# A change to a kernel

A Trainium2 kernel in raw Bass. Each change is traced through the code before it is run; then its result is given, and at the end why.

## The inputs

From the reference program:

~~~python
kernel_name = 'mk_gnn_preln_d1_gnn_r32_da4fb7'
~~~

The reference program's inputs, by name, type and shape:

~~~text
x: float32 [50000, 160]
src: int32 [50000]
dst: int32 [50000]
edge_attr_32: float32 [50000, 32]
node_vec1: float32 [50000, 1]
L0_gnn_W1: float32 [64, 8, 64]
L0_gnn_W2: float32 [32, 8, 64]
L0_gnn_W3: float32 [64, 8, 32]
L0_gnn_W4: float32 [32, 8, 32]
L0_gnn_Wm: float32 [160, 160]
L0_gnn_bm: float32 [160]
L0_gnn_Wu: float32 [320, 160]
L0_gnn_bu: float32 [160]
~~~

## The kernel

This version passes the check below. Parts that the changes do not touch are left out, as marked.

~~~python
import concourse.bass as bass
from concourse import mybir
from contextlib import ExitStack
F32 = mybir.dt.float32
BF16 = mybir.dt.bfloat16
I32 = mybir.dt.int32
ALU = mybir.AluOpType
ACT = mybir.ActivationFunctionType
N = 50000
S0, V0 = 64, 32
D = S0 + 3 * V0
EB = 8
DE = EB + 3 * EB
EPS = 1e-5
P = 128
G = 4
T = -(-N // (P * G)) * G
NB = T // G
NPAD = P * T
# ... lines 20 to 44 stand in the diff
        self.slot = u % RING
        self.par = u % 2
        self.turn = i * (UNROLL // RING) + u // RING
def after(k, n):
# ... lines 49 to 64 stand in the diff
        def sb(name, shape, dt):
            return ctx.enter_context(nc.sbuf_tensor(name, shape, dt))
        def sem(name):
            return ctx.enter_context(nc.semaphore(name))
        h_dram = nc.dram_tensor("h_dram", (NPAD, D), F32, kind="Internal").ap()
        et_dram = nc.dram_tensor("et_dram", (NB * 3 * DE, W), BF16, kind="Internal").ap()
        ident = sb("ident", [P, P], F32)
# ... lines 72 to 81 stand in the diff
        wma = sb("wma", [P, D], F32)
        wmb = sb("wmb", [P, D], F32)
        wmta = sb("wmta", [P, 2, P], F32)
        wmtb = sb("wmtb", [P, 2, P], F32)
        wub = sb("wub", [P, 2, D], F32)
        wfa = sb("wfa", [P, D], F32)
        wfb = sb("wfb", [P, D], F32)
        wta = sb("wta", [P, D], F32)
        wtb = sb("wtb", [P, D], F32)
        perm_a = sb("perm_a", [P, D], F32)
        perm_b = sb("perm_b", [V0, D], F32)
        src_i = sb("src_i", [P, NB, G], I32)
        dst_i = sb("dst_i", [P, NB, G], I32)
        part_i = sb("part_i", [P, 2, NB, G], I32)
        src_f = sb("src_f", [P, NB, 2, G], F32)
        src_b = sb("src_b", [P, NB, 2, G], BF16)
        prod = sb("prod", [P, 2, PRODUCTS, W], F32)
        prod_flat = prod[:, :, :, :].rearrange("p a b c -> p (a b c)")
# ... lines 100 to 106 stand in the diff
        er_s = sb("er_s", [P, 2, G, DE], F32)
        et_w = sb("et_w", [3 * DE, RING, W], BF16)
# ... lines 109 to 112 left out
        eps = sb("eps", [P, 1], F32)
        hta = sb("hta", [P, 2, W], F32)
        htb = sb("htb", [P, 2, W], F32)
# ... lines 116 to 121 stand in the diff
        count = sb("count", [P, G], F32)
        shift = sb("shift", [P, G], F32)
        row_f = sb("row_f", [P, 2, G], F32)
        m_s = sb("m_s", [P, G, D], F32)
        dd_s = sb("dd_s", [P, 2, G, D], F32)
        dst_slot = sb("dst_slot", [P, 2, G], I32)
        srcf_slot = sb("srcf_slot", [P, 2, 2, G], F32)
# ... lines 129 to 142 stand in the diff
        s_passed = sem("pool_waits_passed")
        s_passed_v = sem("vector_waits_passed")
# ... lines 145 to 151 left out
        s_h = sem("node_relu")
        s_ht_ps = sem("node_transposed")
        s_ht = sem("node_transposed_copied")
        s_base_ps = sem("node_product")
        s_base = sem("node_base")
        s_split = sem("edge_split_chain")
        s_ep = sem("edge_split")
        s_et_ps = sem("edge_transposed")
        s_et = sem("edge_transposed_copied")
# ... lines 161 to 165 left out
        s_mslot = sem("src_slots_ready")
        s_gath = [sem(f"h_gathered{q}") for q in range(2)]
# ... lines 168 to 173 stand in the diff
        s_md = sem("messages_in_psum")
        s_mdc = sem("messages_copied")
# ... lines 176 to 179 left out
        def rows(ap, p0, p1, width, g):
            return ap.rearrange("(p t) c -> p (t c)", t=T)[p0:p1, bass.ds(g * (G * width), G * width)]
        x_head = x[0:(P - 1) * T, :]
        e_head = e[0:(P - 1) * T, :]
        def tail_rows(ap, width, g):
            return ap[(P - 1) * T:N, :].rearrange("(p t) c -> p (t c)", p=1)[:, bass.ds(g * (G * width), G * width)]
        N_WLOAD = [0]
# ... lines 187 to 200 stand in the diff
                    sp.dma_start(d[0:SPLIT, :], rows(head, 0, SPLIT, width, g)).then_inc(s[q], 16)
                    sp.dma_start(d[SPLIT:P - 1, :], rows(head, SPLIT, P - 1, width, g)).then_inc(s[q], 16)
                    if full:
                        sp.dma_start(d[P - 1:P, :], tail_rows(whole, width, g)).then_inc(s[q], 16)
                    else:
                        sp.sem_inc(s[q], 16)
            def store(g, q):
                sp.wait_ge(s_h, g + 1)
                sp.dma_start(rows(h_dram, 0, P, D, g), h_s[:, q].rearrange("p g c -> p (g c)")).then_inc(s_hst[q], 16)
                sp.wait_ge(s_et, g + 1)
                sp.dma_start(et_dram[bass.ds(g * (3 * DE), 3 * DE), :], et_w[:, q, :]).then_inc(s_est[q], 16)
                sp.wait_ge(s_base, g + 1)
                sp.dma_start(rows(out, 0, P, D, g), base_s[:, q].rearrange("p g c -> p (g c)")).then_inc(s_bst[q], 16)
            AHEAD = RING - 1
# ... lines 215 to 223 stand in the diff
                    node_block(i * RING + (q + 1), (q + 1) % RING, True)
            for g in range(43, 50):
                node_block(g, g % RING, g + AHEAD < B_FULL)
            with sp.Fori(7, 13) as i:
                for q in range(RING):
                    node_block(i * RING + (q + 1), (q + 1) % RING, False)
            for g in range(NB - AHEAD, NB):
                store(g, g % RING)
            for q in range(RING):
# ... lines 233 to 245 stand in the diff
            pool.memset(ident_b[:, :], 0.0).then_inc(s_const, 1)
            pool.memset(pick[:, :], 0.0).then_inc(s_const, 1)
            pool.memset(sum_b[:, :], 0.0).then_inc(s_const, 1)
            pool.memset(upto[:, :], 1.0).then_inc(s_const, 1)
            pool.iota(dump_row[:, :], [[0, 1]], base=DUMP, channel_multiplier=1,
                      allow_small_or_imprecise_dtypes=True).then_inc(s_const, 1)
            pool.wait_ge(s_const, 6)
            for m in (ident, ident_b):
                pool.affine_select(out=m[:, :], in_=m[:, :], compare_op=ALU.not_equal, fill=1.0, base=0,
                                   pattern=[[-1, P]], channel_multiplier=1).then_inc(s_const, 1)
            pool.affine_select(out=upto[:, :], in_=upto[:, :], compare_op=ALU.is_ge, fill=0.0, base=0,
                               pattern=[[-1, P]], channel_multiplier=1).then_inc(s_const, 1)
            for n in range(3):
                pool.affine_select(out=pick[:, :], in_=pick[:, :], compare_op=ALU.not_equal, fill=1.0, base=-DE * n,
                                   pattern=[[-1, DE]], channel_multiplier=1).then_inc(s_const, 1)
                pool.wait_ge(s_const, 10 + n)
            for n in range(4):
                pool.affine_select(out=sum_b[:, :], in_=sum_b[:, :], compare_op=ALU.not_equal, fill=1.0, base=-V0 * n,
                                   pattern=[[-1, V0]], channel_multiplier=1).then_inc(s_const, 1)
                pool.wait_ge(s_const, 13 + n)
            def wait(s, value):
                pool.wait_ge(s, value)
                pool.sem_inc(s_passed, 1)
            def split(b):
# ... lines 270 to 272 left out
                wait(s_e[b.slot], (b.turn + 1) * 48)
                if after(b.g, 2):
                    wait(s_et_ps, b.g - 1)
                part, rest, e_in = ep_s[:, b.par], er_s[:, b.par], e_s[:, b.slot]
                link(pool.tensor_copy(part[:, :, 0, :], e_in), 1)
                link(pool.tensor_tensor(rest, e_in, part[:, :, 0, :], ALU.subtract), 2)
# ... lines 279 to 285 stand in the diff
                    in_offset=bass.IndirectOffsetOnAxis(ap=dst_slot[:, q, t:t + 1], axis=0),
                ).then_inc(s_gath[q], 16)
            def scatter(k, q, t):
                if t in (0, 2):
                    wait(s_mdc, k * 4 + 3 + t // 2)
                if after(k, 1) or t > 0:
# ... lines 292 to 296 left out
            for q in range(RING):
                pool.wait_ge(s_hst[q], 16 * (NB // RING))
# ... lines 299 to 302 left out
            for q in range(RING):
                pool.wait_ge(s_bst[q], 16 * (NB // RING))
            def edge_block(k, q, with_gather=True):
                if with_gather:
                    wait(s_aux, k * AUX + 2)
                    wait(s_dslot, k + 3)
                if after(k, 2):
                    wait(s_rows, k - 1)
                for t in range(G):
                    if with_gather:
                        gather(k + 2, q, t)
                    if after(k, 2):
                        scatter(k - 2, q, t)
            for k in range(4):
                edge_block(k, k % 2)
            with pool.Fori(2, NB // 2 - 1) as i:
                for q in range(2):
                    edge_block(i * 2 + q, q)
            for k in range(NB - 2, NB + 2):
                edge_block(k, k % 2, with_gather=False)
# ... lines 323 to 357 stand in the diff
                    act.wait_ge(s_rstd, b.g - 1)
                nc.scalar.activation(std[:, b.par, :], mv[:, b.par, :, 1], ACT.Sqrt, bias=eps[:, 0:1],
                                     scale=1.0).then_inc(s_std, 1)
            def relu(b):
                act.wait_ge(s_z, b.g + 1)
                if after(b.g, RING):
                    act.wait_ge(s_hst[b.slot], b.turn * 16)
                nc.scalar.activation(h_s[:, b.slot, :, 0:S0], z_s[:, b.par, :, 0:S0], ACT.Relu)
                nc.scalar.activation(h_s[:, b.slot, :, S0:D].rearrange("p g (i c) -> p g i c", i=3),
                                     z_s[:, b.par, :, S0:D].rearrange("p g (c i) -> p g i c", i=3),
                                     ACT.Relu).then_inc(s_h, 1)
            def copy_transposed(b):
                act.wait_ge(s_ht_ps, b.g + 1)
                if after(b.g, 2):
                    act.wait_ge(s_base_ps, b.g - 1)
                nc.scalar.activation(hta[:, b.par, :], ps[:, b.par, :], ACT.Copy)
                nc.scalar.activation(htb[0:V0, b.par, :], ps[0:V0, 2, :], ACT.Copy).then_inc(s_ht, 1)
                act.wait_ge(s_et_ps, b.g + 1)
# ... lines 376 to 383 stand in the diff
            def slot_src(k, q):
                nc.scalar.activation(srcf_slot[:, q].rearrange("p a g -> p (a g)"),
# ... lines 386 to 406 stand in the diff
                    act.wait_ge(s_scat, (k - 1) * (G * 16))
                j = n % 2
                dest = m_s[:, 2 * j:2 * j + 2, :] if n < 2 else dd_s[:, q, 2 * j:2 * j + 2, :]
                nc.scalar.activation(dest, ps[:, 7, 0:2 * D].rearrange("p (a b) -> p a b", a=2), ACT.Copy).then_inc(s_mdc, 1)
            def copy_tp(k):
                act.wait_ge(s_contr, k + 1)
                if after(k, 1):
                    act.wait_ge(s_md, (k - 1) * 4 + 2)
# ... lines 415 to 421 stand in the diff
                    copy_tp(k - 1)
                if nxt:
                    if prev:
                        act.wait_ge(s_same, k)
                    slot_src(k + 1, o)
# ... lines 427 to 508 stand in the diff
                    last = v.bn_stats(out=stats[:, b.par, t, :], in_=x_s[:, b.slot, t, :])
# ... lines 510 to 512 left out
                for t in range(G):
                    last = v.bn_aggr(out=mv[:, b.par, t, :], in_=stats[:, b.par, t, :])
                last.then_inc(s_var, 1)
            def normalise(b):
                dve.wait_ge(s_std, b.g + 1)
                v.reciprocal(rstd[:, b.par, :], std[:, b.par, :]).then_inc(s_rstd, 1)
                dve.wait_ge(s_rstd, b.g + 1)
                if after(b.g, 2):
                    dve.wait_ge(s_h, b.g - 1)
# ... lines 522 to 525 left out
            def add_base(b):
                dve.wait_ge(s_base_ps, b.g + 1)
                if after(b.g, RING):
                    dve.wait_ge(s_bst[b.slot], b.turn * 16)
                for j in range(2):
                    last = v.tensor_tensor(base_s[:, b.slot, 2 * j:2 * j + 2, :],
# ... lines 532 to 553 stand in the diff
                                    pair, ALU.mult)
                    last = v.tensor_tensor(prod[:, q, f + 2:f + 4, :], op[:, Y3:Y3 + 2, :], pair, ALU.mult)
                last.then_inc(s_prod, 1)
            def owners(k, q):
                dve.wait_ge(s_rep, k * STEPS + OWNERS + 1)
                dve.wait_ge(s_mslot, k + 1)
# ... lines 560 to 566 stand in the diff
                dve.wait_ge(s_prod, k * STEPS + OWNERS + 1)
                v.scalar_tensor_tensor(out=shift[:, :], in0=count[:, :], scalar=1.5, in1=srcf_slot[:, q, 1, :],
                                       op0=ALU.is_gt, op1=ALU.mult).then_inc(s_shift, 1)
                dve.wait_ge(s_shift, k + 1)
                v.tensor_tensor(row_f[:, q, :], shift[:, :], srcf_slot[:, q, 0, :], ALU.add).then_inc(s_same, 1)
            def row_numbers(k, q):
                dve.wait_ge(s_same, k + 1)
# ... lines 574 to 598 stand in the diff
            last.then_inc(s_wt_ps, 1)
            pe.wait_ge(s_wt_sb, 1)
            for n in range(2):
                mm(ps[:, 2 + n, 0:D], wmta[:, n, :], wub[:, 0, :], start=True, stop=False)
# ... lines 603 to 637 stand in the diff
                if n == 0:
                    pe.wait_ge(s_gath[q], (c + 1) * (G * 16))
                    for t in range(G):
                        r = nc.tensor.transpose(ps[:, 6, P * t:P * (t + 1)], hg[:, q, t, 0:P], ident[:, :])
                elif n == 1:
# ... lines 643 to 649 stand in the diff
                    pe.wait_ge(s_etl[q], (c + 1) * 16)
                if u == OWNERS:
# ... lines 652 to 686 stand in the diff
                if u == EV2:
                    for j in range(2):
                        for i3 in range(3):
                            last = mm(tp_v[i3], sum_b[:, :], pr[:, FIRST[EV0 + i3] + 2 + j, :], start=False, stop=(j == 1))
                    last.then_inc(s_contr, 1)
            def messages(k, q, n):
                if n == 0:
                    pe.wait_ge(s_tp, k + 1)
                if n > 0 or after(k, 1):
                    pe.wait_ge(s_mdc, k * 4 + n)
                for t in (2 * (n % 2), 2 * (n % 2) + 1):
                    o = ps[:, 7, D * (t % 2):D * (t % 2 + 1)]
                    if n < 2:
                        mm(o, tpa[:, P * t:P * (t + 1)], wfa[:, :], start=True, stop=False)
                        last = mm(o, tpb[:, P * t:P * (t + 1)], wfb[:, :], start=False, stop=True)
# ... lines 702 to 721 stand in the diff
            edge_block(1, 1, 0)
            with pe.Fori(1, NB // 2 - 1) as i:
                for q in range(2):
                    edge_block(i * 2 + q, q, i)
# ... lines 726 to 731 stand in the diff
        "L0_gnn_bm", "L0_gnn_Wu", "L0_gnn_bu"]
# ... lines 733 to 746 left out
~~~

## The check

Each version is built for the chip and then run in the instruction-level simulator with its race detector on. The run must end, and the outputs must be finite and agree with the reference within bounds. A version can fail by a data race, a semaphore race, a deadlock, NaN or inf, wrong values, a read of memory that it has not written, or a refusal by the build. The simulator fills memory that was never written with NaN and refuses most reads of bytes that still belong to an earlier tile.

## Change 1, to the kernel above

~~~diff
--- before.py
+++ after.py
@@ -20,25 +20,24 @@
 TAIL = N - (P - 1) * T
 B_FULL = TAIL // G
 SPLIT = 112
-W = G * P
-DUMP = N
-assert TAIL % G == 0 and NPAD >= N + P
 RING = 7
 UNROLL = 2 * RING
 assert NB % UNROLL == 0
-STEPS = 7
-ES_A, ES_B, ES_C, OWNERS, EV0, EV1, EV2 = range(STEPS)
-REPS = {ES_A: (0, 1), ES_B: (2, 4), ES_C: (3, 5), EV0: (6, 7), EV1: (8, 9), EV2: (10, 11)}
-CHUNKS = {ES_A: 2, ES_B: 4, ES_C: 4, OWNERS: 0, EV0: 4, EV1: 4, EV2: 4}
+STEPS = 6
+ES0, ES1, OWNERS, EV0, EV1, EV2 = range(STEPS)
+REPS = {ES0: (0,), ES1: (1,), EV0: (2, 3), EV1: (4, 5), EV2: (6, 7)}
+CHUNKS = {ES0: 5, ES1: 5, OWNERS: 0, EV0: 4, EV1: 4, EV2: 4}
 FIRST = [sum(CHUNKS[v] for v in range(u)) for u in range(STEPS)]
 PRODUCTS = sum(CHUNKS.values())
-XS, XV, Y3 = 0, 1, 4
-OPERANDS = 6
-AUX_STEP = {0: 0, 4: 1, 5: 2, 6: 3}
-MD_STEP = {2: 0, 4: 1, 5: 2, 6: 3}
+XS, XV, Y3 = 0, 2, 5
+OPERANDS = 7
+BY_DMA = ((XS, 0), (XS + 1, V0), (XV, S0))
+AUX_STEP = {0: 0, 3: 1, 4: 2, 5: 3}
 AUX = 4
-def nothing(b):
-    pass
+MD_STEP = {1: (2, 3), 3: (1, 0), 4: (1, 1), 5: (1, 2)}
+W = G * P
+DUMP = N
+assert TAIL % G == 0 and NPAD >= N + P and S0 == 2 * V0 and P == 4 * V0
 class At:
     def __init__(self, i, u):
         self.g = i * UNROLL + u
@@ -49,16 +48,17 @@
     return not isinstance(k, int) or k >= n
 def pass_over_nodes(engine, *stages):
     for u in range(UNROLL):
-        for j, stage in enumerate(stages[:u + 1]):
-            stage(At(0, u - j))
+        for stage, lag in stages:
+            if u >= lag:
+                stage(At(0, u - lag))
     with engine.Fori(1, NB // UNROLL) as i:
         for u in range(UNROLL):
-            for j, stage in enumerate(stages):
-                stage(At(i, u - j))
-    for u in range(len(stages) - 1):
-        for j, stage in enumerate(stages):
-            if j > u:
-                stage(At(NB // UNROLL - 1, UNROLL + u - j))
+            for stage, lag in stages:
+                stage(At(i, u - lag))
+    for u in range(max(lag for _, lag in stages)):
+        for stage, lag in stages:
+            if u < lag:
+                stage(At(NB // UNROLL - 1, UNROLL + u - lag))
 def tp_message_passing(nc, x, src, dst, e, w1, w2, w3, w4, wm, bm, wu, bu, out):
     ctx = ExitStack()
     with ctx:
@@ -72,10 +72,10 @@
         ident_b = sb("ident_b", [P, P], BF16)
         upto = sb("upto", [P, P], F32)
         pick = sb("pick", [3 * DE, DE], BF16)
-        rep = sb("rep", [3 * DE, 12, P], BF16)
+        rep = sb("rep", [3 * DE, 8, P], BF16)
         sum_b = sb("sum_b", [P, V0], F32)
         dump_row = sb("dump_row", [P, 1], F32)
-        w1c = sb("w1c", [P, 4, S0], F32)
+        w1c = sb("w1c", [P, 2, 2, S0], F32)
         w2c = sb("w2c", [P, 2, S0], F32)
         w4c = sb("w4c", [P, 2, V0], F32)
         w3c = sb("w3c", [P, 2, P], F32)
@@ -100,7 +100,7 @@
         ring_cols = RING * G * D
         x_s, h_s = (prod_flat[:, n * ring_cols:(n + 1) * ring_cols].rearrange("p (r g d) -> p r g d", r=RING, g=G)
                     for n in range(2))
-        z_s = sb("z_s", [P, 2, G, D], F32)
+        z_s = prod_flat[:, 2 * ring_cols:2 * ring_cols + 2 * G * D].rearrange("p (q g d) -> p q g d", q=2, g=G)
         base_s = sb("base_s", [P, RING, G, D], F32)
         e_s = sb("e_s", [P, RING, G, DE], F32)
         ep_s = sb("ep_s", [P, 2, G, 3, DE], BF16)
@@ -116,6 +116,7 @@
         et = sb("et", [3 * DE, 2, W], BF16)
         hg = sb("hg", [P, 2, G, D], F32)
         operand = sb("operand", [P, 2, OPERANDS, W], F32)
+        ht_raw = sb("ht_raw", [P, W], F32)
         tpa = sb("tpa", [P, W], F32)
         tpb = sb("tpb", [P, W], F32)
         same = sb("same", [P, 2, G, P], F32)
@@ -129,14 +130,19 @@
         srcb_slot = sb("srcb_slot", [P, 2, 2, G], BF16)
         row_slot = sb("row_slot", [P, 2, G], I32)
         ps = ctx.enter_context(nc.psum_tensor("ps", [P, 8, W], F32))
-        def pair_of(q, u):
-            n = 2 * ((q * STEPS + u) % 2)
+        def pair_of(u):
+            n = 2 * (u % 2)
             return ps[:, n:n + 2, :]
         n_et = ps[0:3 * DE, 7, 0:W // 2].bitcast(BF16)
+        s_wuload = sem("node_weights_loaded")
         s_wload = sem("weights_loaded")
         s_iload = sem("indices_loaded")
         s_const = sem("pool_constants")
+        s_zero = sem("weights_zeroed")
+        s_pad = sem("indices_padded")
         s_prep = sem("vector_prep")
+        s_wt = sem("node_weights_ready")
+        s_scaled = sem("tensor_product_weights_ready")
         s_wt_ps = sem("weights_transposed")
         s_wt_sb = sem("weights_copied")
         s_tables = sem("tables_ready")
@@ -168,6 +174,7 @@
         s_rep = sem("edge_replicated")
         s_prod = sem("products_ready")
         s_contr = sem("products_contracted")
+        s_oper = [sem(f"operands_replicated{q}") for q in range(2)]
         s_aux = sem("aux_in_psum")
         s_auxc = sem("aux_copied")
         s_tp = sem("tensor_product_copied")
@@ -187,14 +194,6 @@
         block = ctx.enter_context(nc.Block())
         @block.sync
         def _(sp):
-            for table, flat in ((src_i, src), (dst_i, dst)):
-                if table is src_i:
-                    sp.wait_ge(s_prep, 2)
-                v = table[:, :, :].rearrange("p b g -> p (b g)")
-                head = flat[0:(P - 1) * T].rearrange("(p t) -> p t", t=T)
-                sp.dma_start(v[0:SPLIT, :], head[0:SPLIT, :]).then_inc(s_iload, 16)
-                sp.dma_start(v[SPLIT:P - 1, :], head[SPLIT:P - 1, :]).then_inc(s_iload, 16)
-                sp.dma_start(v[P - 1:P, 0:TAIL], flat[(P - 1) * T:N].rearrange("(p t) -> p t", p=1)).then_inc(s_iload, 16)
             def load(g, q, full):
                 for dst_t, head, whole, width, s in ((x_s, x_head, x, D, s_x), (e_s, e_head, e, DE, s_e)):
                     d = dst_t[:, q].rearrange("p g c -> p (g c)")
@@ -215,9 +214,16 @@
             def node_block(g, q, full):
                 load(g + AHEAD, (q + AHEAD) % RING, full)
                 store(g, q)
-            sp.wait_ge(s_prep, 4)
             for g in range(AHEAD):
                 load(g, g, True)
+            for table, flat in ((src_i, src), (dst_i, dst)):
+                if table is src_i:
+                    sp.wait_ge(s_pad, 1)
+                v = table[:, :, :].rearrange("p b g -> p (b g)")
+                head = flat[0:(P - 1) * T].rearrange("(p t) -> p t", t=T)
+                sp.dma_start(v[0:SPLIT, :], head[0:SPLIT, :]).then_inc(s_iload, 16)
+                sp.dma_start(v[SPLIT:P - 1, :], head[SPLIT:P - 1, :]).then_inc(s_iload, 16)
+                sp.dma_start(v[P - 1:P, 0:TAIL], flat[(P - 1) * T:N].rearrange("(p t) -> p t", p=1)).then_inc(s_iload, 16)
             node_block(0, 0, True)
             with sp.Fori(0, 6) as i:
                 for q in range(RING):
@@ -233,13 +239,22 @@
                 sp.wait_ge(s_est[q], 16 * (NB // RING))
             def load_et(k, q):
                 sp.dma_start(et[:, q, :], et_dram[bass.ds(k * (3 * DE), 3 * DE), :]).then_inc(s_etl[q], 16)
+            def replicate_operands(k, q):
+                sp.wait_ge(s_auxc, k * AUX + 1)
+                for slot, row in BY_DMA:
+                    for r in range(4):
+                        sp.dma_start(operand[V0 * r:V0 * (r + 1), q, slot, :],
+                                     ht_raw[row:row + V0, :]).then_inc(s_oper[q], 16)
             load_et(0, 0)
             load_et(1, 1)
+            replicate_operands(0, 0)
+            replicate_operands(1, 1)
             with sp.Fori(1, NB // 2) as i:
                 for q in range(2):
                     k = i * 2 + q
                     sp.wait_ge(s_rep, (k - 2) * STEPS + STEPS)
                     load_et(k, q)
+                    replicate_operands(k, q)
         @block.gpsimd
         def _(pool):
             pool.memset(ident[:, :], 0.0).then_inc(s_const, 1)
@@ -279,7 +294,7 @@
                 link(pool.tensor_copy(part[:, :, 1, :], rest), 3)
                 link(pool.tensor_tensor(rest, rest, part[:, :, 1, :], ALU.subtract), 4)
                 pool.tensor_copy(part[:, :, 2, :], rest).then_inc(s_ep, 1)
-            pass_over_nodes(pool, split)
+            pass_over_nodes(pool, (split, 0))
             def gather(k, q, t):
                 pool.indirect_dma_start(
                     out=hg[:, q, t, :], out_offset=None, in_=h_dram,
@@ -323,35 +338,32 @@
             pool.wait_ge(s_scat, NB * G * 16)
         @block.scalar
         def _(act):
-            def ld(dst_ap, src_ap):
-                act.dma_start(dst_ap, src_ap).then_inc(s_wload, 16)
-                N_WLOAD[0] += 16
-            act.wait_ge(s_prep, 1)
-            for b in range(EB):
-                ld(w1c[S0 * (b % 2):S0 * (b % 2 + 1), b // 2, :], w1[:, b, :])
-                ld(w2c[V0 * (b % 4):V0 * (b % 4 + 1), b // 4, :], w2[:, b, :])
-                ld(w4c[V0 * (b % 4):V0 * (b % 4 + 1), b // 4, :], w4[:, b, :])
+            def ld(dst_ap, src_ap, s=s_wload):
+                act.dma_start(dst_ap, src_ap).then_inc(s, 16)
+                if s is s_wload:
+                    N_WLOAD[0] += 16
+            def in_order(dst_a, dst_b, mat, s=s_wload):
+                vec = mat[S0:D, :].rearrange("(c i) n -> c i n", i=3)
+                ld(dst_a[0:S0, :], mat[0:S0, :], s)
+                ld(dst_a[S0:S0 + V0, :], vec[:, 0, :], s)
+                ld(dst_a[S0 + V0:P, :], vec[:, 1, :], s)
+                ld(dst_b[0:V0, :], vec[:, 2, :], s)
+            act.wait_ge(s_zero, 1)
+            in_order(wta, wtb, wu[0:D, :], s_wuload)
+            ld(wtb[V0:V0 + 1, :], bu.rearrange("(o n) -> o n", o=1), s_wuload)
+            act.wait_ge(s_zero, 2)
+            for r in range(4):
+                rows_r = slice(V0 * r, V0 * (r + 1))
+                for j in range(2):
+                    ld(w1c[rows_r, j, :, :], w1[:, 4 * j + r, :].rearrange("(h a) c -> a h c", h=2))
+                ld(w2c[rows_r, :, :], w2.rearrange("a (j r) c -> r a j c", r=4)[r])
+                ld(w4c[rows_r, :, :], w4.rearrange("a (j r) c -> r a j c", r=4)[r])
             ld(w3c[0:S0, :, :], w3.rearrange("a (j b) c -> a j (b c)", j=2))
-            def in_order(dst_a, dst_b, mat):
-                vec = mat[S0:D, :].rearrange("(c i) n -> c i n", i=3)
-                ld(dst_a[0:S0, :], mat[0:S0, :])
-                ld(dst_a[S0:S0 + V0, :], vec[:, 0, :])
-                ld(dst_a[S0 + V0:P, :], vec[:, 1, :])
-                ld(dst_b[0:V0, :], vec[:, 2, :])
             in_order(wma, wmb, wm)
             ld(wmb[V0:V0 + 1, :], bm.rearrange("(o n) -> o n", o=1))
             ld(wmb[S0:P, :], wm[0:S0, :])
-            in_order(wta, wtb, wu[0:D, :])
-            ld(wtb[V0:V0 + 1, :], bu.rearrange("(o n) -> o n", o=1))
             ld(wub[:, 0, :], wu[D:D + P, :])
             ld(wub[0:D - P, 1, :], wu[D + P:2 * D, :])
-            act.wait_ge(s_wt_ps, 1)
-            nc.scalar.activation(wmta[:, :, :], ps[:, 0, 0:2 * P].rearrange("p (a b) -> p a b", a=2), ACT.Copy)
-            nc.scalar.activation(wmtb[0:V0, :, :], ps[0:V0, 1, 0:2 * P].rearrange("p (a b) -> p a b", a=2),
-                                 ACT.Copy).then_inc(s_wt_sb, 1)
-            act.wait_ge(s_wt_ps, 2)
-            nc.scalar.activation(wfa[:, :], ps[:, 2, 0:D], ACT.Copy)
-            nc.scalar.activation(wfb[:, :], ps[:, 3, 0:D], ACT.Copy).then_inc(s_wt_sb, 1)
             def deviation(b):
                 act.wait_ge(s_var, b.g + 1)
                 if after(b.g, 2):
@@ -376,8 +388,14 @@
                 if after(b.g, RING):
                     act.wait_ge(s_est[b.slot], b.turn * 16)
                 nc.scalar.activation(et_w[:, b.slot, :], n_et, ACT.Copy).then_inc(s_et, 1)
-            pass_over_nodes(act, deviation, relu, copy_transposed)
-            act.wait_ge(s_tables, 1)
+            pass_over_nodes(act, (copy_transposed, 2), (deviation, 0), (relu, 1))
+            act.wait_ge(s_wt_ps, 1)
+            nc.scalar.activation(wmta[:, :, :], ps[:, 0, 0:2 * P].rearrange("p (a b) -> p a b", a=2), ACT.Copy)
+            nc.scalar.activation(wmtb[0:V0, :, :], ps[0:V0, 1, 0:2 * P].rearrange("p (a b) -> p a b", a=2),
+                                 ACT.Copy).then_inc(s_wt_sb, 1)
+            act.wait_ge(s_wt_ps, 2)
+            nc.scalar.activation(wfa[:, :], ps[:, 2, 0:D], ACT.Copy)
+            nc.scalar.activation(wfb[:, :], ps[:, 3, 0:D], ACT.Copy).then_inc(s_wt_sb, 1)
             def slot_dst(k, q):
                 nc.scalar.activation(dst_slot[:, q, :], dst_i[:, bass.ds(k, 1), :].rearrange("p b g -> p (b g)"),
                                      ACT.Copy).then_inc(s_dslot, 1)
@@ -386,21 +404,23 @@
                                      src_f[:, bass.ds(k, 1)].rearrange("p b a g -> p (b a g)"), ACT.Copy)
                 nc.scalar.activation(srcb_slot[:, q].rearrange("p a g -> p (a g)"),
                                      src_b[:, bass.ds(k, 1)].rearrange("p b a g -> p (b a g)"), ACT.Copy).then_inc(s_mslot, 1)
-            def copy_aux(k, q, n):
+            def copy_aux(k, q, n, turn):
                 act.wait_ge(s_aux, k * AUX + n + 1)
                 if n == 0:
-                    for r in range(2):
-                        last = nc.scalar.activation(operand[S0 * r:S0 * (r + 1), q, XS, :], ps[0:S0, 6, :], ACT.Copy)
-                    for i3 in range(2):
-                        for r in range(4):
-                            last = nc.scalar.activation(operand[V0 * r:V0 * (r + 1), q, XV + i3, :],
-                                                        ps[S0 + V0 * i3:S0 + V0 * (i3 + 1), 6, :], ACT.Copy)
+                    if after(k, 1):
+                        act.wait_ge(s_oper[1 - q], (turn + 1) * (4 * len(BY_DMA) * 16))
+                    if after(k, 2):
+                        act.wait_ge(s_prod, (k - 1) * STEPS)
+                    nc.scalar.activation(ht_raw[:, :], ps[:, 6, :], ACT.Copy).then_inc(s_auxc, 1)
+                    act.wait_ge(s_auxc, k * AUX + 1)
+                    for r in range(4):
+                        nc.scalar.activation(operand[V0 * r:V0 * (r + 1), q, XV + 1, :], ht_raw[S0 + V0:P, :], ACT.Copy)
                 elif n == 1:
                     for r in range(4):
                         last = nc.scalar.activation(operand[V0 * r:V0 * (r + 1), q, XV + 2, :], ps[0:V0, 6, :], ACT.Copy)
+                    last.then_inc(s_auxc, 1)
                 else:
-                    last = nc.scalar.activation(operand[:, q, Y3 + n - 2, :], ps[:, 6, :], ACT.Copy)
-                last.then_inc(s_auxc, 1)
+                    nc.scalar.activation(operand[:, q, Y3 + n - 2, :], ps[:, 6, :], ACT.Copy).then_inc(s_auxc, 1)
             def copy_md(k, q, n):
                 act.wait_ge(s_md, k * 4 + n + 1)
                 if n == 2 and after(k, 2):
@@ -415,7 +435,7 @@
                 nc.scalar.activation(tpa[:, :], ps[:, 4, :], ACT.Copy)
                 nc.scalar.activation(tpb[0:V0, :], ps[0:V0, 5, :], ACT.Copy)
                 nc.scalar.activation(tpb[S0:P, :], ps[S0:P, 5, :], ACT.Copy).then_inc(s_tp, 1)
-            def edge_block(k, q, nxt=True, nxt2=True):
+            def edge_block(k, q, c, nxt=True, nxt2=True):
                 o = 1 - q
                 prev = after(k, 1)
                 if prev:
@@ -427,82 +447,67 @@
                 if nxt2:
                     act.wait_ge(s_aux, k * AUX + 2)
                     slot_dst(k + 2, q)
-                if nxt and prev:
-                    act.wait_ge(s_prod, k * STEPS)
-                for n in range(4):
-                    if nxt:
-                        copy_aux(k + 1, o, n)
+                if nxt:
+                    copy_aux(k + 1, o, 0, c)
+                if after(k, 2):
+                    copy_md(k - 2, q, 3)
+                for n in range(3):
                     if prev:
                         copy_md(k - 1, o, n)
+                    if nxt:
+                        copy_aux(k + 1, o, n + 1, c)
             slot_dst(0, 0)
             slot_dst(1, 1)
             slot_src(0, 0)
             for n in range(AUX):
-                copy_aux(0, 0, n)
-            for k in range(4):
-                edge_block(k, k % 2)
-            with act.Fori(2, NB // 2 - 1) as i:
+                copy_aux(0, 0, n, None)
+            edge_block(0, 0, 0)
+            edge_block(1, 1, 0)
+            with act.Fori(1, NB // 2 - 1) as i:
                 for q in range(2):
-                    edge_block(i * 2 + q, q)
-            edge_block(NB - 2, 0, nxt2=False)
-            edge_block(NB - 1, 1, nxt=False, nxt2=False)
+                    edge_block(i * 2 + q, q, i)
+            edge_block(NB - 2, 0, NB // 2 - 1, nxt2=False)
+            edge_block(NB - 1, 1, NB // 2 - 1, nxt=False, nxt2=False)
             copy_tp(NB - 1)
+            copy_md(NB - 2, 0, 3)
             for n in range(4):
                 copy_md(NB - 1, 1, n)
         @block.vector
         def _(dve):
             v = nc.vector
-            for m in (w3c[:, :, :], wmb[:, :], wub[:, :, :], wtb[:, :], wmtb[:, :, :]):
+            v.memset(wtb[:, :], 0.0).then_inc(s_zero, 1)
+            for m in (w3c[:, :, :], wmb[:, :], wub[:, :, :], wmtb[:, :, :]):
                 last = v.memset(m, 0.0)
+            last.then_inc(s_zero, 1)
+            for m, value in ((htb[:, :, :], 0.0), (tpb[:, :], 0.0), (perm_a[:, :], 0.0), (perm_b[:, :], 0.0),
+                             (eps[:, :], EPS), (dst_i[:, :, :], 0)):
+                last = v.memset(m, value)
             last.then_inc(s_prep, 1)
-            v.memset(dst_i[:, :, :], 0)
-            v.memset(eps[:, :], EPS)
-            v.memset(tpb[:, :], 0.0)
             dve.wait_ge(s_const, 6)
             v.tensor_scalar(src_i[:, :, :].rearrange("p b g -> p (b g)"),
-                            dump_row[:, 0:1].to_broadcast([P, T]), 0.0, None, ALU.add).then_inc(s_prep, 1)
-            v.memset(htb[:, :, :], 0.0).then_inc(s_prep, 1)
-            v.memset(x_s[:, :, :, :], 0.0)
-            v.memset(e_s[:, :, :, :], 0.0).then_inc(s_prep, 1)
-            dve.wait_ge(s_prep, 4)
+                            dump_row[:, 0:1].to_broadcast([P, T]), 0.0, None, ALU.add).then_inc(s_pad, 1)
+            dve.wait_ge(s_prep, 1)
             v.memset(tpb[V0:V0 + 1, :], 1.0)
-            v.memset(htb[V0:V0 + 1, :, :], 1.0).then_inc(s_prep, 1)
-            dve.wait_ge(s_const, 12)
-            for r in range(12):
-                if r < 4:
-                    cols, n = pick[:, 2 * r:2 * r + 2], S0
-                elif r < 6:
-                    cols, n = pick[:, 4 * (r - 4):4 * (r - 4) + 4], V0
-                else:
-                    i3, j = (r - 6) // 2, (r - 6) % 2
-                    cols, n = pick[:, EB:DE].rearrange("k (b i) -> k i b", i=3)[:, i3, 4 * j:4 * j + 4], V0
-                v.tensor_copy(rep[:, r, :].rearrange("k (b a) -> k b a", a=n),
-                              cols[:, :, None].to_broadcast([3 * DE, P // n, n]))
-            dve.wait_ge(s_wload, N_WLOAD[0])
-            half = 0.5 ** 0.5
-            for m, scale in ((w1c, (S0 * EB) ** -0.5 * half), (w2c, (3.0 * V0 * EB) ** -0.5 * half),
-                             (w4c, (V0 * EB) ** -0.5 * half), (w3c, (S0 * EB) ** -0.5 * half)):
-                v.tensor_scalar(m[:, :, :], m[:, :, :], scale, None, ALU.mult)
-            v.memset(perm_a[:, :], 0.0)
-            v.memset(perm_b[:, :], 0.0).then_inc(s_prep, 1)
-            dve.wait_ge(s_prep, 6)
+            v.memset(htb[V0:V0 + 1, :, :], 1.0)
             dve.wait_ge(s_const, 9)
             v.tensor_copy(perm_a[0:S0, 0:S0], ident[0:S0, 0:S0])
-            for i3, (m, r0) in enumerate(((perm_a, S0), (perm_a, S0 + V0), (perm_b, 0))):
+            for m, r0, i3 in ((perm_a, S0, 0), (perm_a, S0 + V0, 1), (perm_b, 0, 2)):
                 last = v.tensor_copy(m[r0:r0 + V0, S0:D].rearrange("r (c i) -> r i c", i=3)[:, i3, :],
                                      ident[r0:r0 + V0, r0:r0 + V0])
             last.then_inc(s_prep, 1)
-            dve.wait_ge(s_prep, 7)
+            dve.wait_ge(s_prep, 2)
+            dve.wait_ge(s_wuload, 80)
             v.tensor_tensor(wta[:, :], wta[:, :], perm_a[:, :], ALU.add)
-            v.tensor_tensor(wtb[0:V0, :], wtb[0:V0, :], perm_b[:, :], ALU.add).then_inc(s_prep, 1)
-            dve.wait_ge(s_iload, 96)
-            v.tensor_copy(src_f[:, :, 0, :], src_i[:, :, :])
-            v.tensor_scalar(part_i[:, 0], src_i[:, :, :], 8, 8, ALU.logical_shift_right, ALU.logical_shift_left)
-            v.tensor_scalar(part_i[:, 1], src_i[:, :, :], 255, None, ALU.bitwise_and).then_inc(s_prep, 1)
-            dve.wait_ge(s_prep, 9)
-            v.tensor_scalar(src_f[:, :, 1, :], src_f[:, :, 0, :], -1.0, dump_row[:, 0:1], ALU.mult, ALU.add)
-            v.tensor_copy(src_b[:, :, 0, :], part_i[:, 0])
-            v.tensor_copy(src_b[:, :, 1, :], part_i[:, 1]).then_inc(s_tables, 1)
+            v.tensor_tensor(wtb[0:V0, :], wtb[0:V0, :], perm_b[:, :], ALU.add).then_inc(s_wt, 1)
+            dve.wait_ge(s_const, 12)
+            for r in range(8):
+                if r < 2:
+                    cols = pick[:, 4 * r:4 * r + 4]
+                else:
+                    i3, j = (r - 2) // 2, (r - 2) % 2
+                    cols = pick[:, EB:DE].rearrange("k (b i) -> k i b", i=3)[:, i3, 4 * j:4 * j + 4]
+                v.tensor_copy(rep[:, r, :].rearrange("k (b a) -> k b a", a=V0),
+                              cols[:, :, None].to_broadcast([3 * DE, 4, V0]))
             def statistics(b):
                 dve.wait_ge(s_x[b.slot], (b.turn + 1) * 48)
                 for t in range(G):
@@ -532,22 +537,34 @@
                                            ps[:, 3 + 2 * b.par + j, 0:2 * D].rearrange("p (a b) -> p a b", a=2),
                                            x_s[:, b.slot, 2 * j:2 * j + 2, :], ALU.add)
                 last.then_inc(s_base, 1)
-            pass_over_nodes(dve, statistics, normalise, nothing, add_base)
-            def products(k, q, u):
+            pass_over_nodes(dve, (statistics, 0), (normalise, 1), (add_base, 3))
+            dve.wait_ge(s_iload, 96)
+            v.tensor_copy(src_f[:, :, 0, :], src_i[:, :, :])
+            v.tensor_scalar(part_i[:, 0], src_i[:, :, :], 8, 8, ALU.logical_shift_right, ALU.logical_shift_left)
+            v.tensor_scalar(part_i[:, 1], src_i[:, :, :], 255, None, ALU.bitwise_and).then_inc(s_prep, 1)
+            dve.wait_ge(s_prep, 3)
+            v.tensor_scalar(src_f[:, :, 1, :], src_f[:, :, 0, :], -1.0, dump_row[:, 0:1], ALU.mult, ALU.add)
+            v.tensor_copy(src_b[:, :, 0, :], part_i[:, 0])
+            v.tensor_copy(src_b[:, :, 1, :], part_i[:, 1]).then_inc(s_tables, 1)
+            dve.wait_ge(s_wload, N_WLOAD[0])
+            half = 0.5 ** 0.5
+            for m, scale in ((w1c[:, :, :, :], (S0 * EB) ** -0.5 * half), (w2c[:, :, :], (3.0 * V0 * EB) ** -0.5 * half),
+                             (w4c[:, :, :], (V0 * EB) ** -0.5 * half), (w3c[:, :, :], (S0 * EB) ** -0.5 * half)):
+                last = v.tensor_scalar(m, m, scale, None, ALU.mult)
+            last.then_inc(s_scaled, 1)
+            def products(k, q, c, u):
                 dve.wait_ge(s_rep, k * STEPS + u + 1)
                 if u == 0:
                     dve.wait_ge(s_auxc, (k + 1) * AUX)
+                    dve.wait_ge(s_oper[q], (c + 1) * (4 * len(BY_DMA) * 16))
                     if after(k, 2):
                         dve.wait_ge(s_contr, k - 1)
-                pair = pair_of(q, u)
+                pair = pair_of(u)
                 op = operand[:, q]
                 f = FIRST[u]
-                if u == ES_A:
-                    last = v.tensor_tensor(prod[:, q, f:f + 2, :], op[:, XS:XS + 1, :].to_broadcast([P, 2, W]), pair, ALU.mult)
-                elif u in (ES_B, ES_C):
-                    v.tensor_tensor(prod[:, q, f, :], op[:, XS, :], pair[:, 0, :], ALU.mult)
-                    last = v.tensor_tensor(prod[:, q, f + 1:f + 4, :], op[:, XV:XV + 3, :],
-                                           pair[:, 1:2, :].to_broadcast([P, 3, W]), ALU.mult)
+                if u in (ES0, ES1):
+                    last = v.tensor_tensor(prod[:, q, f:f + 5, :], op[:, XS:XS + 5, :],
+                                           pair[:, 0:1, :].to_broadcast([P, 5, W]), ALU.mult)
                 else:
                     i3 = u - EV0
                     v.tensor_tensor(prod[:, q, f:f + 2, :], op[:, XV + i3:XV + i3 + 1, :].to_broadcast([P, 2, W]),
@@ -560,7 +577,7 @@
                 if after(k, 2):
                     dve.wait_ge(s_md, (k - 2) * 4 + 4)
                 for t in range(G):
-                    last = v.scalar_tensor_tensor(out=same[:, q, t, :], in0=pair_of(q, OWNERS)[:, 0, P * t:P * (t + 1)],
+                    last = v.scalar_tensor_tensor(out=same[:, q, t, :], in0=pair_of(OWNERS)[:, 0, P * t:P * (t + 1)],
                                                   scalar=srcf_slot[:, q, 0, t:t + 1], in1=upto[:, :],
                                                   op0=ALU.is_equal, op1=ALU.mult, accum_out=count[:, t:t + 1])
                 last.then_inc(s_prod, 1)
@@ -574,25 +591,54 @@
                 if after(k, 2):
                     dve.wait_ge(s_scat, (k - 1) * (G * 16))
                 v.tensor_copy(row_slot[:, q, :], row_f[:, q, :]).then_inc(s_rows, 1)
-            def edge_block(k, q):
+            def edge_block(k, q, c):
                 for u in range(STEPS):
                     if u == OWNERS:
                         owners(k, q)
                     else:
-                        products(k, q, u)
+                        products(k, q, c, u)
                     if u == EV0 and after(k, 1):
                         row_numbers(k - 1, 1 - q)
             for k in range(2):
-                edge_block(k, k)
+                edge_block(k, k, 0)
             with dve.Fori(1, NB // 2) as i:
                 for q in range(2):
-                    edge_block(i * 2 + q, q)
+                    edge_block(i * 2 + q, q, i)
             row_numbers(NB - 1, 1)
         @block.tensor
         def _(pe):
             mm = nc.tensor.matmul
+            pe.wait_ge(s_const, 16)
+            pe.wait_ge(s_wt, 1)
+            def transposes(b):
+                pe.wait_ge(s_h, b.g + 1)
+                if after(b.g, 1):
+                    pe.wait_ge(s_ht, b.g)
+                for t in range(G):
+                    nc.tensor.transpose(ps[:, b.par, P * t:P * (t + 1)], h_s[:, b.slot, t, 0:P], ident[:, :])
+                for t in range(G):
+                    last = nc.tensor.transpose(ps[0:V0, 2, P * t:P * (t + 1)], h_s[:, b.slot, t, P:D], ident[:, :])
+                last.then_inc(s_ht_ps, 1)
+                pe.wait_ge(s_ep, b.g + 1)
+                if after(b.g, 1):
+                    pe.wait_ge(s_et, b.g)
+                for t in range(G):
+                    last = nc.tensor.transpose(n_et[:, P * t:P * (t + 1)],
+                                               ep_s[:, b.par, t].rearrange("p a b -> p (a b)"), ident_b[:, :])
+                last.then_inc(s_et_ps, 1)
+            def product(b):
+                pe.wait_ge(s_ht, b.g + 1)
+                if after(b.g, 2):
+                    pe.wait_ge(s_base, b.g - 1)
+                for t in range(G):
+                    o = ps[:, 3 + 2 * b.par + t // 2, D * (t % 2):D * (t % 2 + 1)]
+                    mm(o, hta[:, b.par, P * t:P * (t + 1)], wta[:, :], start=True, stop=False)
+                    last = mm(o, htb[:, b.par, P * t:P * (t + 1)], wtb[:, :], start=False, stop=True)
+                last.then_inc(s_base_ps, 1)
+            pass_over_nodes(pe, (product, 1), (transposes, 0))
+            pe.wait_ge(s_base, NB)
+            pe.wait_ge(s_et, NB)
             pe.wait_ge(s_wload, N_WLOAD[0])
-            pe.wait_ge(s_const, 16)
             for n, m in enumerate((wma, wmb)):
                 nc.tensor.transpose(ps[:, 0, P * n:P * (n + 1)], m[:, 0:P], ident[:, :])
                 last = nc.tensor.transpose(ps[0:D - P, 1, P * n:P * (n + 1)], m[:, P:D], ident[:, :])
@@ -603,35 +649,7 @@
                 last = mm(ps[:, 2 + n, 0:D], wmtb[:, n, :], wub[:, 1, :], start=False, stop=True)
             last.then_inc(s_wt_ps, 1)
             pe.wait_ge(s_wt_sb, 2)
-            pe.wait_ge(s_prep, 8)
-            def transposes(b):
-                pe.wait_ge(s_h, b.g + 1)
-                if after(b.g, 1):
-                    pe.wait_ge(s_ht, b.g)
-                for t in range(G):
-                    nc.tensor.transpose(ps[:, b.par, P * t:P * (t + 1)], h_s[:, b.slot, t, 0:P], ident[:, :])
-                for t in range(G):
-                    last = nc.tensor.transpose(ps[0:V0, 2, P * t:P * (t + 1)], h_s[:, b.slot, t, P:D], ident[:, :])
-                last.then_inc(s_ht_ps, 1)
-                pe.wait_ge(s_ep, b.g + 1)
-                if after(b.g, 1):
-                    pe.wait_ge(s_et, b.g)
-                for t in range(G):
-                    last = nc.tensor.transpose(n_et[:, P * t:P * (t + 1)],
-                                               ep_s[:, b.par, t].rearrange("p a b -> p (a b)"), ident_b[:, :])
-                last.then_inc(s_et_ps, 1)
-            def product(b):
-                pe.wait_ge(s_ht, b.g + 1)
-                if after(b.g, 2):
-                    pe.wait_ge(s_base, b.g - 1)
-                for t in range(G):
-                    o = ps[:, 3 + 2 * b.par + t // 2, D * (t % 2):D * (t % 2 + 1)]
-                    mm(o, hta[:, b.par, P * t:P * (t + 1)], wta[:, :], start=True, stop=False)
-                    last = mm(o, htb[:, b.par, P * t:P * (t + 1)], wtb[:, :], start=False, stop=True)
-                last.then_inc(s_base_ps, 1)
-            pass_over_nodes(pe, transposes, product)
-            pe.wait_ge(s_base, NB)
-            pe.wait_ge(s_et, NB)
+            pe.wait_ge(s_scaled, 1)
             def aux(k, q, c, n):
                 if after(k, 1) or n > 0:
                     pe.wait_ge(s_auxc, k * AUX + n)
@@ -643,7 +661,7 @@
                     for t in range(G):
                         r = nc.tensor.transpose(ps[0:V0, 6, P * t:P * (t + 1)], hg[:, q, t, P:D], ident[:, :])
                 else:
-                    r = mm(ps[:, 6, :], w3c[:, n - 2, :], operand[:, q, XS, :], start=True, stop=True)
+                    r = mm(ps[:, 6, :], w3c[:, n - 2, :], ht_raw[:, :], start=True, stop=True)
                 r.then_inc(s_aux, 1)
             def replicate(k, q, c, u):
                 if u == 0:
@@ -652,35 +670,29 @@
                     pe.wait_ge(s_mslot, k + 1)
                 if after(k, 1) or u >= 2:
                     pe.wait_ge(s_prod, k * STEPS + u - 1)
-                pair = pair_of(q, u)
+                pair = pair_of(u)
                 if u == OWNERS:
                     for t in range(G):
                         for n in range(2):
                             last = mm(pair[:, 0, P * t:P * (t + 1)], srcb_slot[:, q, n, t:t + 1].to_broadcast([P, P]),
                                       ident_b[:, :], start=(n == 0), stop=(n == 1))
                 else:
-                    for j in range(2):
-                        last = mm(pair[:, j, :], rep[:, REPS[u][j], :], et[:, q, :], start=True, stop=True)
+                    for j, r in enumerate(REPS[u]):
+                        last = mm(pair[:, j, :], rep[:, r, :], et[:, q, :], start=True, stop=True)
                 last.then_inc(s_rep, 1)
             tp_s = [ps[0:S0, 4, :], ps[S0:P, 5, :]]
             tp_v = [ps[S0:S0 + V0, 4, :], ps[S0 + V0:P, 4, :], ps[0:V0, 5, :]]
             def contract(k, q, u):
                 pe.wait_ge(s_prod, k * STEPS + u + 1)
-                if u == ES_A and after(k, 1):
+                if u == ES0 and after(k, 1):
                     pe.wait_ge(s_tp, k)
                 pr = prod[:, q]
                 f = FIRST[u]
-                if u == ES_A:
+                if u in (ES0, ES1):
                     for h in range(2):
-                        mm(tp_s[h], w1c[:, h, :], pr[:, f + h, :], start=True, stop=False)
-                elif u == ES_B:
-                    mm(tp_s[0], w1c[:, 2, :], pr[:, f, :], start=False, stop=False)
+                        mm(tp_s[h], w1c[:, u, h, :], pr[:, f + h, :], start=(u == ES0), stop=False)
                     for i3 in range(3):
-                        mm(tp_v[i3], w4c[:, 0, :], pr[:, f + 1 + i3, :], start=True, stop=False)
-                elif u == ES_C:
-                    mm(tp_s[1], w1c[:, 3, :], pr[:, f, :], start=False, stop=False)
-                    for i3 in range(3):
-                        mm(tp_v[i3], w4c[:, 1, :], pr[:, f + 1 + i3, :], start=False, stop=False)
+                        mm(tp_v[i3], w4c[:, u, :], pr[:, f + 2 + i3, :], start=(u == ES0), stop=False)
                 else:
                     for j in range(2):
                         mm(tp_s[j], w2c[:, j, :], pr[:, f + j, :], start=False, stop=(u == EV2))
@@ -702,20 +714,21 @@
                     else:
                         last = mm(o, same[:, q, t, :], m_s[:, t, :], start=True, stop=True)
                 last.then_inc(s_md, 1)
-            CONTRACT = {ES_A: [], ES_B: [], ES_C: [ES_A], OWNERS: [ES_B], EV0: [ES_C], EV1: [EV0], EV2: [EV1]}
+            CONTRACT = {OWNERS: ES0, EV0: ES1, EV1: EV0, EV2: EV1}
             def edge_block(k, q, c, nxt=True):
                 o = 1 - q
-                prev = after(k, 1)
                 for u in range(STEPS):
                     replicate(k, q, c, u)
-                    if u == 0 and prev:
+                    if u == 0 and after(k, 1):
                         contract(k - 1, o, EV2)
-                    for w in CONTRACT[u]:
-                        contract(k, q, w)
+                    if u in CONTRACT:
+                        contract(k, q, CONTRACT[u])
+                    if u in MD_STEP:
+                        ago, n = MD_STEP[u]
+                        if after(k, ago):
+                            messages(k - ago, o if ago == 1 else q, n)
                     if nxt and u in AUX_STEP:
                         aux(k + 1, o, c + q, AUX_STEP[u])
-                    if prev and u in MD_STEP:
-                        messages(k - 1, o, MD_STEP[u])
             for n in range(AUX):
                 aux(0, 0, 0, n)
             edge_block(0, 0, 0)
@@ -726,6 +739,7 @@
             edge_block(NB - 2, 0, NB // 2 - 1)
             edge_block(NB - 1, 1, NB // 2 - 1, nxt=False)
             contract(NB - 1, 1, EV2)
+            messages(NB - 2, 0, 3)
             for n in range(4):
                 messages(NB - 1, 1, n)
 _INS = ["x", "src", "dst", "edge_attr_32", "L0_gnn_W1", "L0_gnn_W2", "L0_gnn_W3", "L0_gnn_W4", "L0_gnn_Wm",
~~~

### Trace

1. Hunks in order.
- Constants: `STEPS` 7→6, new `REPS`, `CHUNKS`, operand slots, `BY_DMA`, `MD_STEP` with a block distance.
- `pass_over_nodes` takes (stage, lag) pairs.
- Tables: `rep` 12→8, `w1c` 4-D, `z_s` aliased into `prod`, `ht_raw` added, `operand` 7 slots.
- `pair_of(u)`; semaphores `s_wuload, s_zero, s_pad, s_wt, s_scaled, s_oper`.
- SP: index loads after the first x/e loads; `replicate_operands` DMAs.
- ACT: new weight loads; weight copies moved behind the node pass; `act.wait_ge(s_tables, 1)` removed; `copy_aux` and `edge_block` rewritten.
- DVE: memsets regrouped, x/e memsets dropped, index tables and scaling moved behind the node pass, products widened.
- PE: node pass first, weight products after it, new step order, last message chunk delayed by one block.

2. Space. `CHUNKS` sums to 5+5+0+4+4+4 = 22, as before (2+4+4+0+4+4+4). `z_s` frees 5120 B and `rep` 1024 B; `ht_raw` takes 2048 B and `operand` 4096 B. The net is zero. The alias ends at column 8960+1280 = 10240 of 2·22·512 = 22528.

3. Do the dropped memsets leave unwritten rows? T = 392, NB = 98, TAIL = 216, B_FULL = 54. Slots 0 to 6 are first filled by blocks 0 to 6, all full, so partition 127 is written before the partial blocks reuse the slot. Later stale rows are finite. Closed by `load(g, g, True)` for slots 0 to 5 and `node_block(0, 0, True)` for slot 6.

4. Node pass order. At trip u ACT runs copy_transposed(u-2), deviation(u), relu(u-1); PE runs product(u-1), transposes(u); DVE runs statistics(u), normalise(u-1), add_base(u-3). copy_transposed(u-2) needs transposes(u-2), which needs relu(u-2), issued by ACT one trip earlier. Product(u-3) ahead of it needs copy_transposed(u-3) and add_base(u-5), both earlier. No cycle. The tail gives g = 98+u-lag, so add_base ends with 95, 96, 97.

5. Node weights. ACT waits `s_zero` 1, then issues four DMAs plus the bias, 5·16 = 80, matching `dve.wait_ge(s_wuload, 80)`. PE waits `s_wt` before the node pass, and the memset of `htb[V0:V0 + 1]` precedes that increment on DVE. `N_WLOAD` is 16+1+4+2+2 = 25 DMAs, 400. PE reads `rep` and the scaled weights after `s_scaled`.

6. PSUM pairs. With six steps, u%2 alternates across blocks too. Replicate at u waits for `s_prod` k·6+u-1, the product of two steps before. Block k, u = 0 needs step 4 of k-1, count k·6-1. Banks 0 to 3 close. Accumulators: bank 4 holds quadrants 0-1, 2, 3 and bank 5 holds 0 and 2-3, each group in its own quadrants with start at `ES0`. The Trainium skill's PSUM page makes the zero region bank × quadrant, so no group clears another.

7. `w1c` holds w1[a+32h, 4j+r] at partition 32r+a, matching operand slot h and rep row j. `w4c` and `w2c` use b = 4j+r likewise. `w3c` rows 64 to 127 are zero, so `ht_raw` as moving operand gives the old product.

8. `ht_raw` and `operand`. Each `replicate_operands` adds 12·16 = 192. ACT for block k+1 waits `s_oper[q]` at (c+1)·192, block k's DMAs, before rewriting `ht_raw`; for k+1 = 3, c = 1, it waits 384. PE's last read of `ht_raw` precedes `s_aux` (k+1)·4+1 in PE order. The wait `s_prod` (k-1)·STEPS frees the operand buffer, and SP starts only after `s_auxc` k·4+1. Products wait for both `s_auxc` and `s_oper`. Two turns never share a semaphore in flight.

9. Messages. Block k issues messages(k-2, 3) at u = 1, before owners(k), which waits `s_md` (k-2)·4+4. ACT copies md(k-2, 3) before md(k-1, 0). `m_s` is overwritten only after a later message count, so PE has finished reading. At the end both sides place (96, 3) ahead of the four of 97. Pool's scatter(k-3) needs md(k-3, 3), copied in ACT block k-1. No cycle is visible; some scatter lines are left out.

10. Index tables. DVE writes after its node pass:
`dve.wait_ge(s_iload, 96)`, then `src_f`, `part_i`, `src_b`, ending in `.then_inc(s_tables, 1)`.
ACT reads `dst_i` in `slot_dst(0, 0)` and `slot_dst(1, 1)`, then `src_f` and `src_b` in `slot_src(0, 0)`. The old guard `act.wait_ge(s_tables, 1)` is gone. Is there a substitute?

11. Between its node pass and `slot_dst(0, 0)` ACT waits only for `s_wt_ps` 1 and 2. PE raises these after `s_base` NB, `s_et` NB, `s_wload` and `s_wt_sb` 1. `s_base` reaches 98 with add_base(97), which DVE issues before the tables. PE's `pe.wait_ge(s_scaled, 1)` would cover the tables, but it comes after both `s_wt_ps` increments and only gates later PE work. `s_wload` is raised by ACT's weight DMAs, not by the index DMAs. The helpers `slot_dst` and `slot_src` are printed and hold no wait.

12. So ACT's read of `src_f[:, 0]` and `src_b[:, 0]` has no path from the DVE writes, and SP's index DMAs raise `s_iload`, which only DVE is seen to await. SP's program order alone proves nothing: the DMA page of the Trainium skill makes only a full semaphore count proof that data landed. The architecture page says the engines run in parallel unless a semaphore stands between them.

13. The timing is also close. After add_base(97) DVE runs six passes over 392 columns, while PE and ACT do a few transposes, eight small matmuls and four copies. ACT may reach `slot_src(0, 0)` before the last `src_b` write. An early read could show as a read of unwritten memory, but the missing order exists on every schedule.

14. Weighing. Spaces, banks, counts and step order hold. One fault is found: removing the `s_tables` wait leaves ACT's reads of `src_f` and `src_b` unordered with DVE's table writes. Unwritten-memory reads or bad scatters are only possible consequences. The forecast is a data race on `src_f`/`src_b` at the start of the edge phase.

Verdict before the run: it fails with a data race (chance of passing: 6 in 100).

### Result

The version failed with a data race.

~~~text
RaceCondition: Single-core race (core 0)
READ(src_f) without proper synchronization with prior op WRITE(src_f) which is DVE instruction #1499, but this READ is only synchronized with DVE instructions through #1498.
Prior Instruction I-3606 : DVE TensorCopy wait:S[indices_loaded]>=96 out=[dt.float32@src_f_set:[[784, 128], [8, 98], [1, 4]]] in=[dt.int32@src_i_set:[[392, 128], [1, 392]]] 
Current Instruction I-2559 : ACT Activation out=[dt.float32@srcf_slot_set:[[16, 128], [1, 8]]] in=[dt.float32@src_f_set:[[784, 128], [1, 8]], 0, 1, 0] func=ActivationFunctionType.Copy 
~~~

## Trying a fix

Steps 10 to 12 found it: I-2559 is `slot_src(0, 0)` reading `src_f`, and I-3606, DVE #1499 behind `indices_loaded` >= 96, is the first table copy. ACT is ordered only through #1498. The removed `s_tables` wait returns, ahead of the `dst_i` reads too.

~~~diff
--- before.py
+++ after.py
@@ -457,4 +457,5 @@
                     if nxt:
                         copy_aux(k + 1, o, n + 1, c)
+            act.wait_ge(s_tables, 1)
             slot_dst(0, 0)
             slot_dst(1, 1)
~~~

The increment of `s_tables` sits on the last `src_b` write, behind the `src_f` writes and the full index count of 96, so `src_f`, `src_b` and `dst_i` are all ordered before ACT reads them. DVE reaches it without needing ACT's edge phase, so no cycle arises, and no space is added. The new operand counts and delayed messages balance in the printed code; a fault in them, hidden until now, is the remaining risk. Chance of passing: 90 in 100.

The patched version passed the check.

The run confirms that the restored wait closes the race and that the printed counts and order end in a passing check; the patched version was not run on a chip. The patch cures the fault. It gives up none of the change: table building stays behind the node pass, and ACT starts its edge phase only once the tables are written. No other printed place needs mending. No run tested the change's hunks one by one.

## Why change 1 failed

The rule is that of the Trainium skill's architecture page: engines run in parallel and synchronize only through semaphores, so a reader needs a wait on a count raised after the write it depends on. In the first kernel `act.wait_ge(s_tables, 1)`, placed between ACT's node pass and its edge phase, gave that order. DVE also built the tables before its node pass there, so ACT's waits on `s_var` in the node pass were already met only after the table writes. The change lost both: it moved the table writes behind the node pass and deleted the wait.

A chip can be harmed: ACT may copy stale `src_f`, and scatter rows follow from it. Not run.

The trace in hindsight. Steps 10 to 12 decided it: the removed wait, the two `s_wt_ps` counts as the only remaining gate, and `s_scaled` placed too late on PE.

Step 13 is false in "eight small matmuls": the `for n in range(2)` loop holds two `mm` calls, so four. The finding does not rest on it.

The message names neither `dst_i` nor `src_b`, so the run bears out step 12 for `src_f` alone. The patched version orders both, because DVE waits for the full index count before the table writes and `s_tables` rises with the last `src_b` write. Step 9 rested partly on left-out scatter lines; the passing run reports no deadlock there.

To carry over. When a setup block moves later on its engine and another engine's wait on its semaphore is deleted, check for each reader which remaining semaphore is raised after the moved writes, not merely after the same engine's earlier work.
